# Summing the last dense expert slot straight into its output row tile

A Trainium2 kernel in raw Bass, reviewed for correctness before it was run.

## The reference

~~~python
import numpy as np
import jax
import jax.numpy as jnp
def _softmax(x, axis=-1):
    return jax.nn.softmax(x, axis=axis)
def _gelu(x):
    return jax.nn.gelu(x, approximate=True)
def _silu(x):
    return jax.nn.silu(x)
def _sigmoid(x):
    return jax.nn.sigmoid(x)
def _layernorm(x, axis=-1, eps=1e-05):
    m = jnp.mean(x, axis=axis, keepdims=True)
    v = jnp.var(x, axis=axis, keepdims=True)
    return (x - m) / jnp.sqrt(v + eps)
def _scatter_add(tgt, idx, src, axis=0):
    return tgt.at[idx].add(src)
def _segment_sum(src, seg, n):
    return jax.ops.segment_sum(src, seg, n)
kernel_name = 'mk_xattn_ffn_d1_seqx_r4_441925'
def setup_inputs(seed: int=0):
    np.random.seed(seed)
    _w = jnp.asarray
    def _rec_inputs():
        import jax
        import jax.numpy as jnp
        _rk = jax.random.key(seed)
        x = 7.22e-05 + 1 * jax.random.normal(jax.random.fold_in(_rk, 1), (2, 1024, 256), jnp.float32)
        _lenS = 1024 - jax.random.randint(jax.random.fold_in(_rk, 7), (2,), 0, max(1, 1024 // 4) + 1, jnp.int32)
        _lenS2 = 64 - jax.random.randint(jax.random.fold_in(_rk, 8), (2,), 0, max(1, 64 // 4) + 1, jnp.int32)
        _ctx_1024P = jax.random.normal(jax.random.fold_in(_rk, 11), (2, 16, 256), jnp.float32)
        _ctx_1024c = jax.random.dirichlet(jax.random.fold_in(_rk, 511), 0.3 * jnp.ones((16,), jnp.float32), (2, 64))
        _ctx_1024t = jnp.einsum('bsk,bkd->bsd', _ctx_1024c, _ctx_1024P)
        _ctx_1024t = _ctx_1024t * jax.lax.rsqrt(jnp.mean(jnp.square(_ctx_1024t)) + 1e-12) * 0.953939
        ctx_1024 = 4.13588e-05 + 0.999923 * (_ctx_1024t + 0.3 * jax.random.normal(jax.random.fold_in(_rk, 611), (2, 64, 256), jnp.float32))
        _validS = jnp.arange(1024)[None, :] < _lenS[:, None]
        _validS2 = jnp.arange(64)[None, :] < _lenS2[:, None]
        _causal = jnp.tril(jnp.ones((1024, 1024), dtype=bool))
        mask_BxSxS2_ik1 = jnp.where(jnp.broadcast_to(_validS2[:, None, :], (2, 1024, 64)), 1, 0).astype(jnp.int32)
        return (x, ctx_1024, mask_BxSxS2_ik1)
    x, ctx_1024, mask_BxSxS2_ik1 = _rec_inputs()
    def _L0_xattn_setup():
        import jax, jax.numpy as jnp
        import numpy as np
        N_HEADS = 16
        D_MODEL = 256
        D_K = D_MODEL // N_HEADS
        B, S = (4, 512)
        NEG_INF = -1000000000.0
        def _proj(x, W, b):
            y = jnp.einsum('bsd,ed->bse', x, W) + b
            Bx, Sx, _ = y.shape
            return y.reshape(Bx, Sx, N_HEADS, D_K).transpose(0, 2, 1, 3)
        key = jax.random.key(seed)
        ks = jax.random.split(key, 12)
        scale = 1.0 / np.sqrt(D_MODEL)
        inp = {'query': jax.random.normal(ks[0], (B, S, D_MODEL), jnp.float32), 'key': jax.random.normal(ks[1], (B, S, D_MODEL), jnp.float32), 'value': jax.random.normal(ks[2], (B, S, D_MODEL), jnp.float32), 'mask': jax.random.randint(ks[3], (B, S, S), 0, 2, jnp.int32), 'Wq': jax.random.normal(ks[4], (D_MODEL, D_MODEL), jnp.float32) * scale, 'bq': jnp.zeros((D_MODEL,), jnp.float32), 'Wk': jax.random.normal(ks[5], (D_MODEL, D_MODEL), jnp.float32) * scale, 'bk': jnp.zeros((D_MODEL,), jnp.float32), 'Wv': jax.random.normal(ks[6], (D_MODEL, D_MODEL), jnp.float32) * scale, 'bv': jnp.zeros((D_MODEL,), jnp.float32), 'Wo': jax.random.normal(ks[7], (D_MODEL, D_MODEL), jnp.float32) * scale, 'bo': jnp.zeros((D_MODEL,), jnp.float32)}
        return inp
    _L0_xattn_all = _L0_xattn_setup()
    _L0_xattn_in = {k: v for k, v in _L0_xattn_all.items() if k in ('Wq', 'bq', 'Wk', 'bk', 'Wv', 'bv', 'Wo', 'bo')}
    del _L0_xattn_all
    def _L0_ffn_setup():
        import jax, jax.numpy as jnp
        import numpy as np
        TAU = 1.0
        K_ROUTE = 3
        EPS = 1e-08
        def _route_combine_weights(x_addr, U, k, tau):
            z = x_addr @ U.T
            topv, topi = jax.lax.top_k(z, k)
            w = jax.nn.softmax(topv / (tau + EPS), axis=1)
            N, L = z.shape
            rows = jnp.arange(N)[:, None]
            return jnp.zeros((N, L), z.dtype).at[rows, topi].add(w)
        def _mixture(inp, C, W):
            L = W.shape[0]
            y = jnp.zeros((inp.shape[0], W.shape[1]), inp.dtype)
            for e in range(L):
                y = y + C[:, e:e + 1] * (inp @ W[e].T)
            return y
        key = jax.random.key(seed)
        ks = jax.random.split(key, 8)
        B, T, D_in, H, D_out, L, d_addr = (8, 2048, 256, 256, 256, 12, 64)
        def unit_rows(k, L_, d_):
            U = jax.random.normal(k, (L_, d_), dtype=jnp.float32)
            U = U - U.mean(axis=1, keepdims=True)
            return U / (jnp.linalg.norm(U, axis=1, keepdims=True) + EPS)
        def norm_tape(k, shape):
            W = jax.random.normal(k, shape, dtype=jnp.float32)
            n = jnp.sqrt(jnp.sum(W * W, axis=tuple(range(1, W.ndim)), keepdims=True)) + 1e-12
            return W / n
        x = jax.random.normal(ks[0], (B, T, D_in), dtype=jnp.float32)
        P_w = jax.random.normal(ks[1], (d_addr, D_in), dtype=jnp.float32) / np.sqrt(D_in)
        U1 = unit_rows(ks[2], L, d_addr)
        U2 = unit_rows(ks[3], L, d_addr)
        U3 = unit_rows(ks[4], L, d_addr)
        W1 = norm_tape(ks[5], (L, H, D_in))
        W2 = norm_tape(ks[6], (L, D_out, H))
        b2 = norm_tape(ks[7], (L, D_out))
        return {'x': x, 'P_w': P_w, 'U1': U1, 'U2': U2, 'U3': U3, 'W1': W1, 'W2': W2, 'b2': b2}
    _L0_ffn_all = _L0_ffn_setup()
    _L0_ffn_in = {k: v for k, v in _L0_ffn_all.items() if k in ('P_w', 'U1', 'U2', 'U3', 'W1', 'W2', 'b2')}
    del _L0_ffn_all
    return {'x': x, 'ctx_1024': ctx_1024, 'mask_BxSxS2_ik1': mask_BxSxS2_ik1, 'L0_xattn_Wq': _L0_xattn_in['Wq'], 'L0_xattn_bq': _L0_xattn_in['bq'], 'L0_xattn_Wk': _L0_xattn_in['Wk'], 'L0_xattn_bk': _L0_xattn_in['bk'], 'L0_xattn_Wv': _L0_xattn_in['Wv'], 'L0_xattn_bv': _L0_xattn_in['bv'], 'L0_xattn_Wo': _L0_xattn_in['Wo'], 'L0_xattn_bo': _L0_xattn_in['bo'], 'L0_ffn_P_w': _L0_ffn_in['P_w'], 'L0_ffn_U1': _L0_ffn_in['U1'], 'L0_ffn_U2': _L0_ffn_in['U2'], 'L0_ffn_U3': _L0_ffn_in['U3'], 'L0_ffn_W1': _L0_ffn_in['W1'], 'L0_ffn_W2': _L0_ffn_in['W2'], 'L0_ffn_b2': _L0_ffn_in['b2']}
def reference(x, ctx_1024, mask_BxSxS2_ik1, L0_xattn_Wq, L0_xattn_bq, L0_xattn_Wk, L0_xattn_bk, L0_xattn_Wv, L0_xattn_bv, L0_xattn_Wo, L0_xattn_bo, L0_ffn_P_w, L0_ffn_U1, L0_ffn_U2, L0_ffn_U3, L0_ffn_W1, L0_ffn_W2, L0_ffn_b2):
    import jax
    import jax.numpy as jnp
    def _L0_xattn_ref(query, key, value, mask, Wq, bq, Wk, bk, Wv, bv, Wo, bo):
        import jax, jax.numpy as jnp
        import numpy as np
        N_HEADS = 16
        D_MODEL = 256
        D_K = D_MODEL // N_HEADS
        B, S = (4, 512)
        NEG_INF = -1000000000.0
        def _proj(x, W, b):
            y = jnp.einsum('bsd,ed->bse', x, W) + b
            Bx, Sx, _ = y.shape
            return y.reshape(Bx, Sx, N_HEADS, D_K).transpose(0, 2, 1, 3)
        q = _proj(query, Wq, bq)
        k = _proj(key, Wk, bk)
        v = _proj(value, Wv, bv)
        scores = jnp.einsum('bhqd,bhkd->bhqk', q, k) / jnp.sqrt(jnp.float32(D_K))
        m = mask[:, None, :, :]
        scores = jnp.where(m == 0, jnp.float32(NEG_INF), scores)
        p_attn = jax.nn.softmax(scores, axis=-1)
        x = jnp.einsum('bhqk,bhkd->bhqd', p_attn, v)
        x = x.transpose(0, 2, 1, 3).reshape(query.shape[0], -1, D_MODEL)
        return jnp.einsum('bsd,ed->bse', x, Wo) + bo
    def _L0_ffn_ref(x, P_w, U1, U2, U3, W1, W2, b2):
        import jax, jax.numpy as jnp
        import numpy as np
        TAU = 1.0
        K_ROUTE = 3
        EPS = 1e-08
        def _route_combine_weights(x_addr, U, k, tau):
            z = x_addr @ U.T
            topv, topi = jax.lax.top_k(z, k)
            w = jax.nn.softmax(topv / (tau + EPS), axis=1)
            N, L = z.shape
            rows = jnp.arange(N)[:, None]
            return jnp.zeros((N, L), z.dtype).at[rows, topi].add(w)
        def _mixture(inp, C, W):
            L = W.shape[0]
            y = jnp.zeros((inp.shape[0], W.shape[1]), inp.dtype)
            for e in range(L):
                y = y + C[:, e:e + 1] * (inp @ W[e].T)
            return y
        B, T, D = x.shape
        xf = x.reshape(B * T, D)
        xa = xf @ P_w.T
        C1 = _route_combine_weights(xa, U1, K_ROUTE, TAU)
        C2 = _route_combine_weights(xa, U2, K_ROUTE, TAU)
        C3 = _route_combine_weights(xa, U3, K_ROUTE, TAU)
        h = jax.nn.gelu(_mixture(xf, C1, W1), approximate=False)
        y = _mixture(h, C2, W2) + C3 @ b2
        return y.reshape(B, T, -1)
    x = x + _L0_xattn_ref(_layernorm(x, axis=-1), ctx_1024, ctx_1024, mask_BxSxS2_ik1, L0_xattn_Wq, L0_xattn_bq, L0_xattn_Wk, L0_xattn_bk, L0_xattn_Wv, L0_xattn_bv, L0_xattn_Wo, L0_xattn_bo)
    x = x + _L0_ffn_ref(_layernorm(x, axis=-1), L0_ffn_P_w, L0_ffn_U1, L0_ffn_U2, L0_ffn_U3, L0_ffn_W1, L0_ffn_W2, L0_ffn_b2)
    return x
_drawn_inputs = setup_inputs
def setup_inputs(seed=0):
    import zlib
    import numpy as np
    out = dict(_drawn_inputs(seed))
    spreads = {'L0_xattn_bq': (0.0, 0.364),
     'L0_xattn_bk': (0.0, 0.8),
     'L0_xattn_bv': (0.0, 0.1),
     'L0_xattn_bo': (0.0, 0.1)}
    factors = {'L0_ffn_U1': 8.0, 'L0_ffn_U2': 8.0, 'L0_ffn_W1': 8.0, 'L0_ffn_W2': 8.0}
    for name, (base, spread) in spreads.items():
        noise = np.random.default_rng([zlib.crc32(name.encode()), seed]).standard_normal(out[name].shape)
        drawn = base * np.exp(spread * noise) if base else spread * noise
        out[name] = jnp.asarray(drawn.astype(out[name].dtype))
    for name, factor in factors.items():
        out[name] = (out[name] * factor).astype(out[name].dtype)
    return out
~~~

## The kernel before

This version passed the check below.

Parts that the change does not touch are left out, as marked.

~~~python
from contextlib import ExitStack
import concourse.bass as bass
from concourse import mybir
ALU = mybir.AluOpType
ACT = mybir.ActivationFunctionType
AX_X = mybir.AxisListType.X
F32 = mybir.dt.float32
F32R = mybir.dt.float32r
BF16 = mybir.dt.bfloat16
I32 = mybir.dt.int32
U32 = mybir.dt.uint32
P = 128
MASKED = -2.0 ** 99
LN_EPS = 1e-5
TOP_K = 3
def xattn_ffn_kernel(nc: bass.Bass, x, mask, ctx_t, wq_t, bq, wk_t, bk, wv_t, bv, wo_t, bo,
                     p_w, u_t, w1_t, w2_t, b2, out):
    BATCH, SEQ, D = x.shape
    KEYS = mask.shape[2]
    HEADS = 16
    DK = D // HEADS
    C = D // P
    TPB = SEQ // P
    T = BATCH * TPB
    EXPERTS = w1_t.shape[1]
    PAIRS = EXPERTS // 2
    ROUTES = 3 * EXPERTS
    HPC = P // DK
    HP = HEADS // 2
    VW = DK + 1
    CHUNKS = 2 * PAIRS
    RING = 3
    SCALE = float(DK) ** -0.5
    HPG = HPC // 2
    HALF = P // 2
    KBD = 7
    V_SET = KBD + 2 * BATCH
    SETUP = V_SET + 2
    ROW = 32
    SUMS = EXPERTS + 1
    BANK = (0, 1, 2, 3, 4, 6)
    assert 2 * KEYS == P and C == 2 and EXPERTS % 2 == 0
    S1, S = 8, 12
    AT, GATE, ROW_W = D, D + 1, D + 16
    REGION = (S + 1) * P
    ZERO_ROW = EXPERTS * REGION
    LISTED = (S1, S)
    BLOCKS = tuple((n * P * TOP_K + EXPERTS * (P - 1)) // P for n in LISTED)
    FIRST = (0, BLOCKS[0], BLOCKS[0] + BLOCKS[1])
    NOWHERE = 1 << 20
    assert (REGION // P) * EXPERTS <= 256
    LOADS, OUTS, HT, Y_BANK = 8, 8, 3, (3, 4, 6)
    BATCH_REGS, MORE_REGS = 24, 8
    PE_TAILS = (2, 6, 10)
    POOL_TAILS = tuple(t for t in range(S) if t not in PE_TAILS)
    TABLE = 15
    XS = 2
    HS, SUM_LOADS, TAIL_LOADS = 4, 4, 8
    EARLY = 8
    SLOTS = tuple((0, t) for t in range(S1, T)) + tuple((1, t) for t in range(S, T))
    DENSE = T - S1
    EARLY_SLOTS, MID = 2, 9
    EARLY_BANK = (7, 0, 1)
    TAIL_BANK = (5, 7)
    SENT = (8, 9, 10, 0, 1, 11, 2, 3, 4, 5, 6, 7)
    C3_AT = (10, 12, 14, 16, 19, 21, 23, 25, 28, 30, 32, 34, 37, 39, 41, 43)
    C3_SPLIT = (8, 17, 26, 35)
    ROUTE = ((0, 4), (4, 4), (S1, EARLY_SLOTS))
    FOUND, INDEXED, LESSENED, PLACED, SUMMED, WEIGHED, CHOSEN, STEPS = 1, 2, 3, 4, 5, 7, 8, 9
    DENSE_AT, BIAS_AT = S, S + len(SLOTS) - EARLY_SLOTS
    LATE_TOPS = BIAS_AT + T
    LATE_LESS, LATE_SUMMED, LATE_WEIGHED = 1, 2, 4
    RANKS_OF = (2, 3)
    with ExitStack() as ctx:
        def sb(name, shape, dt=F32):
            return ctx.enter_context(nc.sbuf_tensor(name, shape, dt))
        def sem(name):
            return ctx.enter_context(nc.semaphore(name))
        x_all = sb("x_all", [P, T, D])
        mask_all = sb("mask_all", [P, T, KEYS], I32)
        wk_sb = sb("wk_sb", [P, C, D])
# ... lines 82 to 101 left out
        with nc.sbuf_tensor("xd_0", [P, 2, 4, C, P], F32R) as xd_0:
# ... lines 103 to 110 left out
        with nc.sbuf_tensor("late_rows", [P, 2 * half_keys], F32) as late_rows:
            pass
        with nc.sbuf_tensor("xd_1", [P, 2, 2, C, P], F32R) as xd_1:
            pass
        kbd_hh = sb("kbd_hh", [P, BATCH, C, 2, HPG, KEYS], F32R)
        with nc.sbuf_tensor("xd_2", [P, 2, 2, C, P], F32R) as xd_2:
# ... lines 117 to 123 left out
        with nc.sbuf_tensor("below_xs_0", [P, EARLY, C, 2 * D], F32), \
                nc.sbuf_tensor("xs_0", [P, XS, TOP_K, ROW_W], F32) as xs_0:
            pass
        with nc.sbuf_tensor("below_xs_2", [P, EARLY + 2, C, 2 * D], F32), \
                nc.sbuf_tensor("xs_2", [P, XS, TOP_K, ROW_W], F32) as xs_2:
            pass
        w_h = sb("w_h", [P, CHUNKS, C, 2 * D], F32R)
        with nc.sbuf_tensor("below_xs_1", [P, EARLY, C, 2 * D], F32), \
                nc.sbuf_tensor("xs_1", [P, XS, TOP_K, ROW_W], F32) as xs_1:
            pass
        with nc.sbuf_tensor("below_xs_3", [P, EARLY + 2, C, 2 * D], F32), \
                nc.sbuf_tensor("xs_3", [P, XS, TOP_K, ROW_W], F32) as xs_3:
# ... lines 136 to 143 left out
        with nc.sbuf_tensor("bt", [P, 2, HT, C, P], F32R) as bt:
            pass
        with nc.sbuf_tensor("mid", [P, 2 * TOP_K * D], F32) as mid:
# ... lines 147 to 184 left out
        list_rows = [nc.dram_tensor(f"list_rows{i}", (ZERO_ROW + P, ROW_W), F32) for i in range(2)]
        y_token = [nc.dram_tensor(f"y_token{i}", (LISTED[i] * P * TOP_K, D), F32) for i in range(2)]
# ... lines 187 to 193 left out
        base += T * EXPERTS
        c_d = per_tile[:, base:base + len(SLOTS) * EXPERTS].bitcast(F32).rearrange("p (s e) -> p s e", s=len(SLOTS))
        base += len(SLOTS) * EXPERTS
        row_at = []
        for n in LISTED:
# ... lines 199 to 202 left out
        def xs(t):
            return xs_parts[t // XS][:, t % XS, :, :]
        stage_f = stage[:, :, :, :].rearrange("p r c n -> p (r c n)")
        prob_f, prob_tf, s_df = flat(prob), flat(prob_t), flat(s_d)
# ... lines 207 to 220 left out
        tail_in = [wide(stage_f, i) for i in range(4)] + sum_in
        assert len(block_in) == LOADS and len(y_out) == OUTS
        assert len(tail_in) == TAIL_LOADS and len(sum_in) == SUM_LOADS and len(hs_rows) == HS
        xd_h, xd_l = ([w[:, part, i, :, :] for w, n in ((xd_0, 4), (xd_1, 2), (xd_2, 2)) for i in range(n)]
                      for part in range(2))
# ... lines 226 to 232 left out
        lane, lane_row = consts[:, 48:49], consts[:, 49:50]
        row_end, row_count, blocks_of, block_end, region_left, ended = (
            consts[:, 64 + i * 16:64 + i * 16 + EXPERTS] for i in range(6))
        ended_left, ended_w = (consts[:, 160 + i * 16:160 + i * 16 + EXPERTS] for i in range(2))
        left = consts[:, 192:193]
        table_cols = consts[:, 256:256 + 3 * ROW]
        square = flat(wk_sb)[:, 0:EXPERTS * EXPERTS].rearrange("p (a b) -> p a b", a=EXPERTS)
        up_to = flat(wk_sb)[:, 160:160 + EXPERTS * EXPERTS].rearrange("p (a b) -> p a b", a=EXPERTS)
        int_row = bv_sb[:, :].bitcast(I32)
        end_row = [int_row[0:1, i * 16:i * 16 + EXPERTS] for i in range(2)]
        table_rows = [int_row[0:2, 32 + i * 64:32 + i * 64 + BLOCKS[i]] for i in range(2)]
        sum1 = [w[:, :, :].rearrange("p c t -> p (c t)") for w in xf_t]
        sum2 = [xn[:, :], xn_t[:, :, :].rearrange("p c t -> p (c t)")]
        h_in = a_n
        h = xf[:, :]
        banks = ctx.enter_context(nc.psum_tensor("banks", [P, 8, 512], F32))
        ps_s = banks[:, 0:2, :].rearrange("p b (h k) -> p (b h) k", k=KEYS)
        ps_pt = banks[:, 2:4, :].rearrange("p b n -> p (b n)").rearrange("p (j t) -> p j t", t=P)
        ps_v = banks[:, 4, 0:HP * 2 * VW]
        ps_x = halves(banks[:, 5, 0:D])
        ps_a = halves(banks[:, 6, 0:D])
        ps_o = banks[:, 6, 0:D]
        ps_q = halves(banks[:, 7, 0:D])
        ps_g = banks[:, 6, 0:C * ROUTES].rearrange("p (c r) -> p c r", c=C)
        def bank_of(slot, pair):
            return EARLY_BANK[(slot * PAIRS + pair) % len(EARLY_BANK)] if slot < EARLY_SLOTS else BANK[pair]
        def sums_of(slot):
            return sum1 if EARLY_SLOTS <= slot < DENSE else sum2
        ps_t = ps_x
        ps_yb = banks[:, 5, 0:D]
        LAST_Z = T - 3
        ps_z = [banks[:, 4, 384:384 + ROUTES], banks[:, 7, D + P:D + P + ROUTES]]
        ps_rank = [banks[:, b, at:at + n * EXPERTS].rearrange("p (t e) -> p t e", t=n)
                   for b, at, n in ((4, 448, 4), (7, 128, S))]
        ps_end = [banks[:, b, 448:448 + EXPERTS] for b in (4, 7)]
        ps_table = [banks[0:3 * ROW, b, 0:P] for b in (4, 7)]
        ps_c3 = banks[0:3 * ROW, 7, 0:P]
        def place_high_keys(engine, b, signal):
            engine.tensor_tensor(kbd_hh[:, b, :, :, :, :].rearrange("p c g h k -> p (c g) h k"),
                                 kt_hh[:, :, :, b * KEYS:(b + 1) * KEYS].rearrange("p c g k -> p (c g) k").unsqueeze(2)
                                 .to_broadcast([P, 2 * C, HPG, KEYS]),
                                 head_in[:, :].unsqueeze(1).unsqueeze(3).to_broadcast([P, 2 * C, HPG, KEYS]),
                                 ALU.mult).then_inc(signal, 1)
        def place_low_keys(engine, b, signal):
            engine.tensor_tensor(kbd_l[:, b, :, :, :],
                                 kt_l[:, :, b * KEYS:(b + 1) * KEYS].unsqueeze(2).to_broadcast([P, C, HPC, KEYS]),
                                 head_of[:, :].unsqueeze(1).unsqueeze(3).to_broadcast([P, C, HPC, KEYS]),
                                 ALU.mult).then_inc(signal, 1)
        def mask_keys(engine, b, signal):
            engine.wait_ge(mask_in[b], 16)
            engine.tensor_scalar(mask_bias[:, b * TPB:(b + 1) * TPB, :], mask_all[:, b * TPB:(b + 1) * TPB, :],
                                 0, MASKED, ALU.is_equal, ALU.mult).then_inc(signal, 1)
        x_in = [sem(f"x_in{i}") for i in range(4)]
        k_in, q_in, v_in, o_in, ffn_in = (sem(n) for n in ("k_in", "q_in", "v_in", "o_in", "ffn_in"))
        mask_in = [sem(f"mask_in{b}") for b in range(BATCH)]
# ... lines 288 to 340 left out
        c3t_done, c3t_copied = sem("c3t_done"), sem("c3t_copied")
        y_done, y_added = sem("y_done"), sem("y_added")
        pair_done, acc = sem("pair_done"), sem("acc")
        h_ready, ht_done = sem("h_ready"), sem("ht_done")
        h_hi, h_lo = sem("h_hi"), sem("h_lo")
# ... lines 346 to 352 left out
        def rings(first, last, i, ring):
            return len([n for n in range(first, last) if n % ring == i])
        def tail_count(t):
            return 16 * (rings(0, FIRST[2], t % TAIL_LOADS, LOADS) + t // TAIL_LOADS + 1)
        block = ctx.enter_context(nc.Block())
        @block.sync
        def _(sp):
            sp.dma_start(wk_sb[:, :, :], rows(wk_t)).then_inc(k_in, 16)
            sp.dma_start(x_all[:, 0:1, :], x_dram[0][:, 0:1, :]).then_inc(x_in[0], 16)
            sp.dma_start(wq_sb[:, :, :], rows(wq_t)).then_inc(q_in, 16)
            sp.dma_start(x_all[:, 1:2, :], x_dram[0][:, 1:2, :]).then_inc(x_in[1], 16)
            sp.dma_start(mask_all[:, 0:TPB, :], mask_dram[0]).then_inc(mask_in[0], 16)
            sp.dma_start(wv_sb[:, :, :], rows(wv_t)).then_inc(v_in, 16)
            sp.dma_start(bv_sb[:, :], bv.partition_broadcast(P)).then_inc(bv_in, 16)
            sp.dma_start(bo_sb[:, :], bo.partition_broadcast(P)).then_inc(bo_in, 16)
            sp.dma_start(x_all[:, 2:TPB, :], x_dram[0][:, 2:TPB, :]).then_inc(x_in[2], 16)
            sp.dma_start(wo_sb[:, :, :], rows(wo_t)).then_inc(o_in, 16)
            sp.dma_start(pw_sb[:, :], p_w).then_inc(ffn_in, 16)
# ... lines 371 to 373 left out
            sp.dma_start(mask_all[:, TPB:T, :], mask_dram[1]).then_inc(mask_in[1], 16)
            sp.dma_start(x_all[:, TPB:T, :], x_dram[1]).then_inc(x_in[3], 16)
            def load_weights(n):
                layer, pair = n // PAIRS, n % PAIRS
# ... lines 378 to 385 left out
            def values(row, most):
                return nc.values_load_multi_w_load_instructions(
                    row, engines=[mybir.EngineType.SP], min_val=0, max_val=most,
                    skip_runtime_bounds_check_because="the table holds no other values")[1]
# ... lines 390 to 398 left out
            def load_first_rows(i):
                j = len(first_rows[i])
                first_rows[i].extend(values(table_rows[i][0:1, j:min(j + BATCH_REGS, BLOCKS[i])], ZERO_ROW))
            def load_block(i, j):
                g = FIRST[i] + j
                if j == len(first_rows[i]):
                    load_first_rows(i)
                if j >= LOADS:
# ... lines 407 to 444 left out
            def store(t):
                sp.dma_start(out_dram[:, t // TPB, t % TPB, :], x_all[:, t, :]).then_inc(stored, 16)
            all_sent(1)
            for t in range(S + TAIL_LOADS):
# ... lines 449 to 455 left out
            for slot in range(DENSE, len(SLOTS)):
                sp.wait_ge(acc, SUMS * slot + SUMS)
                sp.wait_ge(y_added, T)
                store(SLOTS[slot][1])
            sp.wait_ge(stored, 16 * T)
        @block.gpsimd
        def _(pool):
# ... lines 463 to 490 left out
            def inverse_deviation2(t):
# ... lines 492 to 498 left out
                pool.tensor_scalar(shift2[:, :], mean_var2[:, 0:1], rstd2[:, 0:1], -1.0,
                                   ALU.mult, ALU.mult).then_inc(shift2_ready, 1)
            def add_output_bias(t):
                pool.wait_ge(xn_ready, t + 1)
                pool.tensor_tensor(x_all[:, t, :], x_all[:, t, :], bo_sb[:, :], ALU.add).then_inc(xb_ready, 1)
            def split_weights(n):
                pool.wait_ge(w_hi, n + 1)
# ... lines 506 to 645 left out
        def _(act):
# ... lines 647 to 687 left out
            def normalise2(t):
# ... lines 689 to 691 left out
                if t < S1:
                    nc.scalar.activation(xs(t)[:, :, 0:D], x_all[:, t:t + 1, :].to_broadcast([P, TOP_K, D]),
                                         ACT.Identity, bias=shift2[:, 0:1], scale=rstd2[:, 0:1]).then_inc(xf_ready, 1)
                else:
                    nc.scalar.activation(xf[:, :], x_all[:, t, :], ACT.Identity, bias=shift2[:, 0:1],
                                         scale=rstd2[:, 0:1]).then_inc(xf_ready, 1)
            def copy_xf(t):
                act.wait_ge(xft_done, t + 1)
                if t > 1:
                    act.wait_ge(z_done, t - 1)
                nc.scalar.activation(xf_t[t % 2][:, :, :], ps_t, ACT.Copy).then_inc(xf_copied, 1)
                if t >= S1:
                    if t == S1:
                        act.wait_ge(kbd_set, 3)
                        act.wait_ge(v_done, BATCH)
                    if t == S1 + 4:
                        act.wait_ge(s_done, S1)
                    nc.scalar.activation(xd_h[t - S1], ps_t, ACT.Copy).then_inc(xd_hi, 1)
            def copy_z(t):
                act.wait_ge(z_done, t + 1)
                if t == 0:
                    act.wait_ge(mask_set, 1)
                    act.wait_ge(setup_dve, KBD)
                nc.scalar.activation(z_all[:, t, :], ps_z[t // LAST_Z], ACT.Copy).then_inc(z_copied, 1)
            def first_pair(slot):
                layer, t = SLOTS[slot]
                sums = sums_of(slot)
                if slot > 0:
                    act.wait_ge(acc, SUMS * slot)
                else:
                    act.wait_ge(q_done, T)
                act.wait_ge(pair_done, PAIRS * slot + 1)
                if slot < EARLY_SLOTS:
                    act.wait_ge(route, STEPS * len(ROUTE))
                else:
                    act.wait_ge(dense_placed, 4)
                for e in range(2):
                    nc.scalar.activation(sums[e], banks[:, bank_of(slot, 0), e * D:(e + 1) * D], ACT.Copy,
                                         scale=c_d[:, slot, e:e + 1]).then_inc(acc, 1)
            def exponentials(n):
                act.wait_ge(route, STEPS * n + LESSENED)
                count = ROUTE[n][1]
                nc.scalar.activation(top_e[:, 0:count, :], top_d[:, 0:count, :], ACT.Exp).then_inc(e_ready, 1)
            act.wait_ge(consts_set, 6)
            nc.scalar.activation(ident_b[:, :], ident[:, :], ACT.Copy).then_inc(ident_b_set, 1)
            copy_xt(0)
            act.wait_ge(setup_dve, 3)
            for half in range(2):
                nc.scalar.activation(kt_hh[half * HALF:(half + 1) * HALF, :, 0, :].bitcast(F32R),
                                     kt[0:HALF, :, :], ACT.Copy).then_inc(kt_hh_set, 1)
            act.wait_ge(bq_in, 16)
            q_high(0)
            copy_xt(1)
            q_high(1)
            exp_scores(0)
            copy_xt(2)
            act.wait_ge(o_in, 16)
            nc.scalar.activation(wo_h[:, :, :], wo_sb[:, :, :], ACT.Copy).then_inc(wo_hi, 1)
            act.wait_ge(ffn_in, 80)
            act.wait_ge(consts_set, 10)
            for i in range(3):
                r = slice(i * ROW, i * ROW + EXPERTS)
                nc.scalar.activation(b2_hhl[r, :], b2_sb[r, :], ACT.Copy).then_inc(b2_hi, 1)
            copy_pt(0)
# ... lines 756 to 816 left out
            def gelu(t):
                slot = t - S1
                act.wait_ge(acc, SUMS * slot + SUMS)
                if t > S:
                    act.wait_ge(ht_done, t - S)
# ... lines 822 to 825 left out
            def gelu_rows(t):
# ... lines 827 to 835 left out
                else:
                    act.wait_ge(acc, SUMS * (t - S1) + SUMS)
                    src = h_early[t - S1] if t - S1 < EARLY_SLOTS else h_in[:, :]
                hs = hs_rows[n % HS]
# ... lines 840 to 900 left out
            for j in range(BLOCKS[1]):
# ... lines 902 to 906 left out
                if j - 1 in C3_AT:
                    copy_c3t(C3_AT.index(j - 1))
            for slot in range(MID, len(SLOTS)):
                first_pair(slot)
        @block.vector
        def _(dve):
            def statistics(t, parts, dst, done, ready, waited):
                dve.bn_stats(parts[:, :], x_all[:, t, :]).then_inc(done, 1)
                dve.wait_ge(done, t + 1)
                dve.memset(waited[:, :], 0.0)
# ... lines 917 to 924 left out
            def normalise1(t):
# ... lines 926 to 928 left out
                dve.tensor_scalar(xn[:, :], x_all[:, t, :], mean_var[:, 0:1], rstd[:, 0:1],
                                  ALU.subtract, ALU.mult).then_inc(xn_ready, 1)
            def q_low(t):
                dve.wait_ge(q_hi, 2 * t + 2)
# ... lines 933 to 949 left out
            def divide_by_sum(t):
# ... lines 951 to 956 left out
                dve.tensor_tensor(a_n[:, :].rearrange("p (h v) -> p h v", v=DK), pv[:, :, 0:DK],
                                  r_sum[:, :].unsqueeze(2).to_broadcast([P, HEADS, DK]),
                                  ALU.mult).then_inc(a_ready, 1)
            def a_low(t):
                dve.wait_ge(a_hi, t + 1)
# ... lines 962 to 964 left out
            def add_attention(t):
                dve.wait_ge(o_done, t + 1)
                dve.wait_ge(xb_ready, t + 1)
                dve.tensor_tensor(x_all[:, t, :], ps_o, x_all[:, t, :], ALU.add).then_inc(x2_ready, 1)
            def find_top(n):
                first, count = ROUTE[n]
# ... lines 971 to 992 left out
            def weigh_top(n):
# ... lines 994 to 1000 left out
                if first < S1:
                    for i in range(0, count, XS):
                        ins = dve.tensor_tensor(xs_parts[(first + i) // XS][:, :, :, GATE], e[:, i:i + XS, :],
                                                e_rec[:, i:i + XS].unsqueeze(2).to_broadcast([P, XS, TOP_K]), ALU.mult)
                    ins.then_inc(route, 1)
                else:
                    dve.tensor_tensor(top_d[:, 0:count, :], e, e_rec[:, 0:count].unsqueeze(2)
                                      .to_broadcast([P, count, TOP_K]), ALU.mult).then_inc(route, 1)
            def choose(i, count, signal, at):
                dve.wait_ge(signal, at)
# ... lines 1011 to 1019 left out
            def rows_of(i, first, count, l, signal, at):
                dve.wait_ge(rank_done, i + 1)
                dve.tensor_tensor(at_rank[:, 0:count, :, :], at_e[:, 0:count, :, :],
                                  ps_rank[l][:, 0:count, :].unsqueeze(3).to_broadcast([P, count, EXPERTS, TOP_K]),
                                  ALU.mult).then_inc(rank_used, 1)
                dve.wait_ge(signal, at)
                with nc.allow_low_precision(reason="whole numbers up to 256"):
# ... lines 1027 to 1040 left out
            def early_spread(n):
# ... lines 1042 to 1045 left out
                dve.tensor_tensor(at_rank[:, 0:count, :, :], at_e[:, 0:count, :, :],
                                  top_d[:, 0:count, :].unsqueeze(2).to_broadcast([P, count, EXPERTS, TOP_K]),
                                  ALU.mult).then_inc(route, 1)
                dve.wait_ge(route, STEPS * n + CHOSEN)
                dve.tensor_reduce(c_d[:, first - S1:first - S1 + count, :], at_rank[:, 0:count, :, :], AX_X,
                                  ALU.add).then_inc(route, 1)
            def xd_low(t):
# ... lines 1053 to 1066 left out
            def table_counts(i):
# ... lines 1068 to 1074 left out
                dve.tensor_tensor(square, up_to, blocks_of.unsqueeze(1).to_broadcast([P, EXPERTS, EXPERTS]),
                                  ALU.mult).then_inc(table, 1)
                dve.tensor_scalar(region_left, blocks_of, float(-P), float(REGION), ALU.mult,
                                  ALU.add).then_inc(table, 1)
                dve.wait_ge(table, at + 6)
                dve.tensor_reduce(block_end, square, AX_X, ALU.add).then_inc(table, 1)
            def table_places(i):
# ... lines 1082 to 1084 left out
                dve.wait_ge(table, at + 9)
                dve.tensor_tensor(ended_left, ended, region_left, ALU.mult).then_inc(table, 1)
                dve.tensor_tensor(ended_w, ended, w_step, ALU.mult).then_inc(table, 1)
                dve.wait_ge(table, at + 10)
                dve.tensor_reduce(left, ended_left, AX_X, ALU.add).then_inc(table, 1)
# ... lines 1090 to 1099 left out
                dve.wait_ge(w_hi, n + 1)
                dve.tensor_tensor(w_l[:, n, :, :], stage[:, n % RING, :, :], w_h[:, n, :, :].bitcast(F32),
                                  ALU.subtract).then_inc(w_split_late, 1)
            def sum_pair(slot, pair):
                layer, t = SLOTS[slot]
                sums = sums_of(slot)
                dve.wait_ge(pair_done, PAIRS * slot + pair + 1)
                for e in (2 * pair, 2 * pair + 1):
                    product = banks[:, bank_of(slot, pair), (e % 2) * D:(e % 2 + 1) * D]
                    dve.wait_ge(acc, SUMS * slot + (2 if pair == 1 else e - 1))
                    dve.scalar_tensor_tensor(out=sums[e % 2], in0=product, scalar=c_d[:, slot, e:e + 1],
                                             in1=sums[e % 2], op0=ALU.mult, op1=ALU.add).then_inc(acc, 1)
            def last_sum(slot):
                layer, t = SLOTS[slot]
                if slot < EARLY_SLOTS:
                    dve.wait_ge(pv_done, T)
                    dve.wait_ge(acc, SUMS * slot + EXPERTS)
                    dve.tensor_tensor(h_early[slot], sum2[0], sum2[1], ALU.add).then_inc(acc, 1)
                elif layer == 0:
                    if slot == EARLY_SLOTS:
                        dve.wait_ge(at_done, T)
                    elif t <= S:
                        dve.wait_ge(hs_ready, SENT.index(t - 1) + 1)
                    if t > S:
                        dve.wait_ge(h_ready, t - S)
                    dve.wait_ge(acc, SUMS * slot + EXPERTS)
                    dve.tensor_tensor(h_in[:, :], sum1[0], sum1[1], ALU.add).then_inc(acc, 1)
                else:
                    dve.wait_ge(acc, SUMS * slot + EXPERTS - 1)
                    dve.tensor_tensor(x_all[:, t, :], x_all[:, t, :], sum2[0], ALU.add).then_inc(d_half, 1)
                    dve.wait_ge(acc, SUMS * slot + EXPERTS)
                    dve.wait_ge(d_half, t - S + 1)
                    dve.tensor_tensor(x_all[:, t, :], x_all[:, t, :], sum2[1], ALU.add).then_inc(acc, 1)
            def sum_pairs(slot, pairs):
                for pair in pairs:
                    sum_pair(slot, pair)
                    if pair == PAIRS - 1:
                        last_sum(slot)
            dve.wait_ge(x_in[0], 16)
            stats1(0)
            normalise1(0)
            dve.wait_ge(ctx_in, 32)
            dve.tensor_copy(ctx_dup[:, :, :, :, :],
                            ctx_sb[:, :, :].rearrange("p c (b k) -> p (c b) k", b=BATCH).unsqueeze(2)
                            .to_broadcast([P, C * BATCH, 2, KEYS])).then_inc(setup_dve, 1)
            dve.wait_ge(x_in[1], 16)
            stats1(1)
            dve.wait_ge(kt_done, C)
            for c in range(C):
                dve.tensor_scalar(kt[:, c, :], banks[:, 0, c * P:(c + 1) * P], bk_sb[:, c:c + 1], SCALE,
                                  ALU.add, ALU.mult).then_inc(setup_dve, 1)
            dve.wait_ge(setup_dve, 3)
            dve.tensor_copy(kt_h[:, :, :].bitcast(F32R), kt[:, :, :]).then_inc(setup_dve, 1)
            dve.wait_ge(setup_dve, 4)
            dve.tensor_tensor(kt_l[:, :, :], kt[:, :, :], kt_h[:, :, :], ALU.subtract).then_inc(setup_dve, 1)
            for half in range(2):
                dve.tensor_copy(kt_hh[half * HALF:(half + 1) * HALF, :, 1, :].bitcast(F32R),
                                kt[HALF:P, :, :]).then_inc(kt_hh_set, 1)
            normalise1(1)
            mask_keys(dve, 0, setup_dve)
            dve.wait_ge(consts_set, 9)
# ... lines 1161 to 1275 left out
            def late_lessen():
                dve.wait_ge(late_found, len(finds))
                dve.tensor_tensor(late_w[:, :, :], late_top[:, :, 0:TOP_K],
                                  late_top[:, :, 0:1].to_broadcast([P, LATE_TOPS, TOP_K]), ALU.subtract).then_inc(late, 1)
# ... lines 1280 to 1284 left out
            def late_weights():
                dve.wait_ge(late, LATE_SUMMED + 1)
                dve.tensor_tensor(late_w[:, :, :], late_w[:, :, :],
                                  late_sum[:, 1, :].unsqueeze(2).to_broadcast([P, LATE_TOPS, TOP_K]),
                                  ALU.mult).then_inc(late, 1)
            def late_index(r, first, slot, count, at, signal):
                dve.wait_ge(late_found, found[slot])
# ... lines 1292 to 1302 left out
            def late_spread(dst, src, slot, count, signal, at):
                dve.wait_ge(late, LATE_WEIGHED)
                dve.wait_ge(signal, at)
                dve.tensor_tensor(dst[:, 0:count, :, :], src[:, 0:count, :, :],
                                  late_w[:, slot:slot + count, :].unsqueeze(2).to_broadcast([P, count, EXPERTS, TOP_K]),
                                  ALU.mult).then_inc(signal, 1)
            def rank_route(step):
                i = 2
# ... lines 1311 to 1319 left out
            def dense_route(step):
                if step < 3:
                    r, first, slot, count = finds[3 + step]
                    late_index(r, first, slot, count, slot - DENSE_AT, dense_placed if step == 2 else None)
                n = len(SLOTS) - EARLY_SLOTS
                if step == 3:
                    late_place(at_e, n, dense_placed, 1)
                if step == 4:
                    late_spread(at_rank, at_e, DENSE_AT, n, dense_placed, 2)
                if step == 5:
                    dve.wait_ge(dense_placed, 3)
                    dve.tensor_reduce(c_d[:, EARLY_SLOTS:len(SLOTS), :], at_rank[:, 0:n, :, :], AX_X,
                                      ALU.add).then_inc(dense_placed, 1)
            def bias_route(step):
# ... lines 1334 to 1355 left out
            def add_bias(t):
                dve.wait_ge(y_done, t + 1)
                dve.tensor_tensor(x_all[:, t, :], ps_yb, x_all[:, t, :], ALU.add).then_inc(y_added, 1)
            def sum_tail(t):
                if t in PE_TAILS:
# ... lines 1361 to 1363 left out
                else:
                    dve.wait_ge(y_whole, POOL_TAILS.index(t) + 1)
                    y = quarter(tail_in[t % TAIL_LOADS], 0)
                dve.tensor_tensor(x_all[:, t, :], y, x_all[:, t, :], ALU.add).then_inc(x_summed, 1)
            for j in range(BLOCKS[0]):
                block_low(j)
# ... lines 1370 to 1408 left out
            sum_pairs(6, range(4, PAIRS))
            sum_pairs(7, range(1, 3))
            sum_rows(7)
            sum_pairs(7, range(3, 4))
            h_low(14)
            sum_pairs(7, range(4, PAIRS))
            sum_pairs(8, range(1, 3))
            h_low(15)
            for pair in range(3, PAIRS):
                sum_pair(8, pair)
            block_low(FIRST[1])
            last_sum(8)
            for j in range(BLOCKS[1]):
                if j > 0:
                    block_low(FIRST[1] + j)
                if j < 7:
                    bias_route(j)
                if j - 1 in C3_SPLIT:
                    c3_low(C3_SPLIT.index(j - 1))
                if j - 3 in C3_AT:
                    add_bias(C3_AT.index(j - 3))
            sum_pairs(9, range(1, PAIRS))
            sum_pairs(10, range(1, 3))
            sum_tail(0)
            sum_pairs(10, range(3, 4))
            sum_tail(1)
            sum_pairs(10, range(4, PAIRS))
            sum_tail(2)
            sum_tail(3)
            sum_pairs(11, range(1, 2))
            sum_tail(4)
            sum_pairs(11, range(2, 3))
            sum_tail(5)
            sum_tail(6)
            sum_tail(7)
            sum_pairs(11, range(3, 4))
            sum_tail(8)
            sum_pairs(11, range(4, 5))
            for t in range(9, S):
                sum_tail(t)
            sum_pairs(11, range(5, PAIRS))
        @block.tensor
        def _(pe):
            def split_product(dst, left, right):
                (lh, ll), (rh, rl) = left, right
                terms = [(c, a, b) for c in range(C) for a, b in ((lh, rh), (ll, rh), (lh, rl))]
                for i, (c, a, b) in enumerate(terms):
                    ins = pe.matmul(dst, a(c), b(c), start=(i == 0), stop=(i == len(terms) - 1))
                return ins
            def whole(w):
                return lambda c: w[:, c, :]
            def keys_project(m):
                for c in range(C):
                    ins = pe.matmul(banks[:, 0, m * P:(m + 1) * P], wk_sb[:, c, m * P:(m + 1) * P],
                                    ctx_sb[:, c, :], start=(c == 0), stop=(c == C - 1))
# ... lines 1464 to 1562 left out
            def logits(t):
# ... lines 1564 to 1570 left out
                else:
                    pe.wait_ge(acc, SUMS + 8)
                for c in range(C):
                    ins = pe.matmul(ps_z[t // LAST_Z], xf_t[t % 2][:, c, :], router_w[:, c, :],
# ... lines 1575 to 1606 left out
            def early_pairs(first, last):
                for n in range(first, last):
# ... lines 1609 to 1616 left out
                    if n >= len(EARLY_BANK):
                        o = n - len(EARLY_BANK)
                        pe.wait_ge(acc, SUMS * (o // PAIRS) + 2 * (o % PAIRS) + 2)
                    split_product(banks[:, bank_of(slot, pair), :], [whole(part[slot]) for part in (xd_h, xd_l)],
                                  (lambda c: w_h[:, pair, c, :], lambda c: w_l[:, pair, c, :])).then_inc(pair_done, 1)
            pe.wait_ge(k_in, 16)
            pe.wait_ge(ctx_in, 32)
# ... lines 1624 to 1697 left out
            def transpose_block(i, j):
# ... lines 1699 to 1703 left out
                if g < 2:
                    pe.wait_ge(acc, SUMS + 2 * (4 + g) + 2)
                if i == 1 and j < HT:
                    pe.wait_ge(acc, SUMS * (MID - 1) + 2 * (g % HT) + 2)
                if g >= HT:
                    pe.wait_ge(block_lo, g - HT + 1)
# ... lines 1710 to 1713 left out
            def multiply_block(i, j):
# ... lines 1715 to 1723 left out
                if i == 1 and j < HT:
                    pe.wait_ge(acc, SUMS * (MID - 1) + 2 * (HT + g % HT) + 2)
                if g >= HT:
                    pe.wait_ge(block_out, g - HT + 1)
# ... lines 1728 to 1730 left out
            def expert_pairs(slot, pairs):
                layer, t = SLOTS[slot]
                left = [whole(part[t - S1]) for part in (xd_h, xd_l)]
                for pair in pairs:
# ... lines 1735 to 1741 left out
                    else:
                        pe.wait_ge(acc, SUMS * slot - SUMS + 2 * pair + 2)
                    n = layer * PAIRS + pair
                    split_product(banks[:, BANK[pair], :], left,
                                  (lambda c: w_h[:, n, c, :], lambda c: w_l[:, n, c, :])).then_inc(pair_done, 1)
            def transpose_h(t):
                pe.wait_ge(h_ready, t - S + 1)
# ... lines 1749 to 1762 left out
            def expert_bias(t):
                pe.wait_ge(c3t_copied, t + 1)
                if t > 0:
                    pe.wait_ge(y_added, t)
                else:
                    pe.wait_ge(h_lo, T - S)
                pe.matmul(ps_yb, c3_t[:, :], b2_hhl[:, :], start=True, stop=True).then_inc(y_done, 1)
            def add_rows(n):
                t = PE_TAILS[n]
                pe.wait_ge(rows_here[t % TAIL_LOADS], tail_count(t))
                if n == 0:
                    pe.wait_ge(y_added, T)
                if n == 1:
                    pe.wait_ge(c3t_copied, T)
# ... lines 1777 to 1842 left out
_INS = ["x", "mask", "ctx_t", "wq_t", "bq", "wk_t", "bk", "wv_t", "bv", "wo_t", "bo", "p_w", "u_t", "w1_t", "w2_t", "b2"]
_OUTS = [((2, 1024, 256), "float32")]
def kernel(x, ctx_1024, mask_BxSxS2_ik1, L0_xattn_Wq, L0_xattn_bq, L0_xattn_Wk, L0_xattn_bk, L0_xattn_Wv,
# ... lines 1846 to 1867 left out
    for name in _INS:
        a = _np.ascontiguousarray(laid_out[name])
        arrays[f"in_{name}_dram"] = a
        args.append(nc.dram_tensor(f"in_{name}_dram", a.shape, _mybir.dt.from_np(a.dtype), kind="ExternalInput").ap())
    for i, (shape, dtype) in enumerate(_OUTS):
        dt = _mybir.dt.from_np(_np.dtype(dtype))
        args.append(nc.dram_tensor(f"out_{i}_dram", shape, dt, kind="ExternalOutput").ap())
# ... lines 1875 to 1878 left out
~~~

## The change

The last dense slot, layer two of token tile 15, used to gather its even experts in a scratch tile and its odd experts in another, then add both to `x_all` in two steps. Now the even experts accumulate directly onto `x_all[:, 15, :]`: the Vector engine starts the chain with `first_into_x`, and the Scalar engine starts only the odd chain in `sum2[1]`. This removes one addition from the tail of the kernel and lets the Vector engine start the slot itself. The `acc` semaphore keeps thirteen increments per slot, so waits elsewhere keep their values.

~~~diff
--- before.py
+++ after.py
@@ -256,8 +256,10 @@
         ps_g = banks[:, 6, 0:C * ROUTES].rearrange("p (c r) -> p c r", c=C)
         def bank_of(slot, pair):
             return EARLY_BANK[(slot * PAIRS + pair) % len(EARLY_BANK)] if slot < EARLY_SLOTS else BANK[pair]
         def sums_of(slot):
+            if slot == len(SLOTS) - 1:
+                return x_all[:, SLOTS[slot][1], :], sum2[1]
             return sum1 if EARLY_SLOTS <= slot < DENSE else sum2
         ps_t = ps_x
         ps_yb = banks[:, 5, 0:D]
         LAST_Z = T - 3
@@ -715,18 +717,20 @@
                 nc.scalar.activation(z_all[:, t, :], ps_z[t // LAST_Z], ACT.Copy).then_inc(z_copied, 1)
             def first_pair(slot):
                 layer, t = SLOTS[slot]
                 sums = sums_of(slot)
-                if slot > 0:
+                if slot == len(SLOTS) - 1:
+                    act.wait_ge(acc, SUMS * slot + 1)
+                elif slot > 0:
                     act.wait_ge(acc, SUMS * slot)
                 else:
                     act.wait_ge(q_done, T)
                 act.wait_ge(pair_done, PAIRS * slot + 1)
                 if slot < EARLY_SLOTS:
                     act.wait_ge(route, STEPS * len(ROUTE))
                 else:
                     act.wait_ge(dense_placed, 4)
-                for e in range(2):
+                for e in ((1,) if slot == len(SLOTS) - 1 else (0, 1)):
                     nc.scalar.activation(sums[e], banks[:, bank_of(slot, 0), e * D:(e + 1) * D], ACT.Copy,
                                          scale=c_d[:, slot, e:e + 1]).then_inc(acc, 1)
             def exponentials(n):
                 act.wait_ge(route, STEPS * n + LESSENED)
@@ -1123,14 +1127,24 @@
                     if t > S:
                         dve.wait_ge(h_ready, t - S)
                     dve.wait_ge(acc, SUMS * slot + EXPERTS)
                     dve.tensor_tensor(h_in[:, :], sum1[0], sum1[1], ALU.add).then_inc(acc, 1)
+                elif slot == len(SLOTS) - 1:
+                    dve.wait_ge(acc, SUMS * slot + EXPERTS)
+                    dve.tensor_tensor(x_all[:, t, :], x_all[:, t, :], sum2[1], ALU.add).then_inc(acc, 1)
                 else:
                     dve.wait_ge(acc, SUMS * slot + EXPERTS - 1)
                     dve.tensor_tensor(x_all[:, t, :], x_all[:, t, :], sum2[0], ALU.add).then_inc(d_half, 1)
                     dve.wait_ge(acc, SUMS * slot + EXPERTS)
                     dve.wait_ge(d_half, t - S + 1)
                     dve.tensor_tensor(x_all[:, t, :], x_all[:, t, :], sum2[1], ALU.add).then_inc(acc, 1)
+            def first_into_x():
+                slot = len(SLOTS) - 1
+                x_t = x_all[:, SLOTS[slot][1], :]
+                dve.wait_ge(pair_done, PAIRS * slot + 1)
+                dve.wait_ge(y_added, T)
+                dve.scalar_tensor_tensor(out=x_t, in0=banks[:, bank_of(slot, 0), 0:D], scalar=c_d[:, slot, 0:1],
+                                         in1=x_t, op0=ALU.mult, op1=ALU.add).then_inc(acc, 1)
             def sum_pairs(slot, pairs):
                 for pair in pairs:
                     sum_pair(slot, pair)
                     if pair == PAIRS - 1:
@@ -1432,8 +1446,9 @@
             sum_tail(0)
             sum_pairs(10, range(3, 4))
             sum_tail(1)
             sum_pairs(10, range(4, PAIRS))
+            first_into_x()
             sum_tail(2)
             sum_tail(3)
             sum_pairs(11, range(1, 2))
             sum_tail(4)
~~~

## The check

The check is the build for the chip, then a run in the instruction-level simulator with its race detector on. The run must end, and the outputs must be finite and agree with the reference within bounds. The ways it can end:

A. it passes
B. a data race: two accesses to the same memory (SBUF, PSUM or DRAM) that nothing orders, a PSUM bank conflict among them
C. a semaphore race: a wait that different increments can meet, or an increment or clear that is not ordered with a wait and can change what the wait sees
D. deadlock or hang: instructions wait on each other for ever, whether the build finds the cycle, the simulator stops, or the run times out
E. NaN or inf turns up in an output or on the way
F. wrong values: finite, but they differ from the reference by more than the check allows
G. a read of memory that was never written or still holds another tile's data, or an access out of bounds
H. the build refuses the kernel: no space, an operand or instruction that the hardware rules do not allow, or a check of the builder such as low-precision accumulation
I. the chip stops the program with an error

## The review, before the run

`T` is 16, `EXPERTS` 12, `PAIRS` 6 and `SUMS` 13. `SLOTS` has twelve entries, and the last is slot 11 = (1, 15). `acc` stands at 143 when slot 10 ends.

**Counts on `acc`.**
- `first_into_x` raises it to 144.
- ACT's `first_pair(11)` waits for `SUMS * slot + 1` = 144 and issues only e = 1, giving 145.
- `sum_pair(11, 1)` waits for 145 for both experts. The five pairs add ten, giving 155.
- `last_sum(11)` waits for 155 and makes it 156, which is what SP needs before `store(15)`.
- After expert e the count is 143 + e + 1. A wait of 143 + e - 1 therefore means expert e - 2, the previous writer of the same sum, has finished.

**Ambiguous increments on `acc`.** `first_into_x` does not wait on `acc`. It follows `last_sum(10)` on the same engine queue, so 143 and 144 come in order. ACT adds only after 144, and DVE's next increment waits for 145. SP's wait for 143 and PE's highest wait here, 130 + 12 = 142, cannot be met by anything else.

**`x_all[:, 15, :]`.**
- The earlier writer is `add_bias(15)`. `BLOCKS[1]` is 6132 // 128 = 47, so j reaches 46, and j - 3 = 43 is the last entry of `C3_AT`. The call therefore runs before `first_into_x`.
- `dve.wait_ge(y_added, T)` orders its completion. The Trainium skill's VectorE page says the pipeline drain alone does not make a same-engine read-after-write safe, so a wait or an explicit drain has to cover this pair, and this wait is present.
- Each later update in the chain has its `acc` wait.
- `sum_tail` touches only t < 12, and the stores of tiles 12 to 14 read other columns.

**`sum2[1]`.** ACT overwrites it after 144, hence after `last_sum(10)` has read it. Slot 11 no longer uses `sum2[0]`.

**PSUM bank 0.** DVE reads columns 0:256 and ACT reads 256:512. The Trainium skill's PSUM page counts two engines reading one bank and quadrant as a collision even at disjoint columns. ACT's wait for 144 puts its read after DVE's read completes. PE's write is closed by `pair_done` at 67. The tail products use banks 5 and 7.

**`c_d`.** `first_into_x` has no direct wait on `dense_placed`. DVE wrote `c_d` itself. Many earlier DVE waits on `acc` also follow ACT increments issued after `act.wait_ge(dense_placed, 4)`.

**Deadlock.** DVE now waits for `pair_done` 67 before `sum_tail(2)`; it used to wait first for 68, after `sum_tail(3)`. PE's pair 0 of slot 11 needs only `acc` at 132, which is `first_pair(10)`, and pairs 1 to 5 need at most 142. All of these precede `first_into_x` on DVE, and ACT depends on nothing later.

A cycle would need PE to run `add_rows(2)` before pair 0 of slot 11, with that call held for `sum_tail(2)` to free its bank. PE's final order is not shown. DVE consumes tail 10 only after pair 4 of slot 11, so such a placement is unlikely. This early wait deserves the least trust.

**`d_half`.** It loses its fourth increment. The visible waits ask for 1 to 3 in slots 8 to 10, and slot 11 no longer waits on it.

**Operands.** Output, `in0` and `in1` are [128, 256] fp32. One tensor input is in PSUM and one in SBUF, in place, as `sum_pair` already does. `sums_of` returning a tuple indexes like the list.

**Values.** Expert 0 is columns 0:D of pair 0 with `c_d[:, 11, 0:1]`. Every expert is added once and x once. Only fp32 rounding order differs.

Chances: A 92%, B 2%, C 1.5%, D 2.5%, E 0.3%, F 1%, G 0.2%, H 0.4%, I 0.1%.

Forecast: A

## The result

The version passed the check.

## An earlier try

An earlier version of this change failed with a data race:

~~~text
PsumBankConflict: PSUM bank conflict (core 0): DVE READ(banks) and the earlier Activation READ(banks) both use PSUM bank 0, partitions 0-31, and nothing orders them: the earlier instruction is Activation instruction #497 and engine DVE is only synchronized with Activation instructions through #496. Two engines may not access one 2048-byte PSUM bank within the same 32-partition quadrant at the same time, reads included and whether or not their bytes overlap (here partitions 0-127 on Activation and 0-127 on DVE): the bank is one single-ported RAM per partition and the hardware does not arbitrate. On trn2 the NEFF runs to completion and NRT reports TRAINIUM_NC_ERROR_TYPE_PSUM_COLLISION (NRT_EXEC_COMPLETED_WITH_ERR, code 1004), a colliding read can return corrupted data and a colliding Activation or DVE write is mostly dropped; measured for every pairing of a PE write, an Activation read or write and a DVE read or write in one block, clean across quadrants and across banks. Order the two with a semaphore wait, or put them on different banks. (neuron-cc's scheduler fences such pairs, in a pass concourse does not run; Tile serializes the accesses to each PSUM bank.)
[cut]
~~~

From that version to this one:

~~~diff
--- before.py
+++ after.py
@@ -712,19 +712,21 @@
             def copy_z(t):
                 act.wait_ge(z_done, t + 1)
                 if t == 0:
                     act.wait_ge(mask_set, 1)
                     act.wait_ge(setup_dve, KBD)
                 nc.scalar.activation(z_all[:, t, :], ps_z[t // LAST_Z], ACT.Copy).then_inc(z_copied, 1)
             def first_pair(slot):
                 layer, t = SLOTS[slot]
                 sums = sums_of(slot)
-                if slot > 0:
+                if slot == len(SLOTS) - 1:
+                    act.wait_ge(acc, SUMS * slot + 1)
+                elif slot > 0:
                     act.wait_ge(acc, SUMS * slot)
                 else:
                     act.wait_ge(q_done, T)
                 act.wait_ge(pair_done, PAIRS * slot + 1)
                 if slot < EARLY_SLOTS:
                     act.wait_ge(route, STEPS * len(ROUTE))
                 else:
                     act.wait_ge(dense_placed, 4)
                 for e in ((1,) if slot == len(SLOTS) - 1 else (0, 1)):
~~~

## Which parts matter

Each of these was run through the same check:

- the change without its part at lines 719 to 719 (from `if slot > 0:`) of the kernel before: failed with a data race ("PsumBankConflict: PSUM bank conflict (core 0): DVE READ(banks) and the earlier Activation READ(banks) both use PSUM bank 0, partitions 0-31, and nothing orders them: the earlier instruction is Activation instruction #497 and engine DVE is only synchronized with Activation instructions through #496. Two engines may not access one 2048-byte PSUM bank within the same 32-partition quadrant at the same time, reads included and whether or not their bytes overlap (here partitions 0-127 on Activation and 0-127 on DVE): the bank is one single-ported RAM per parti")
- the change without its part at lines 1127 to 1127 (from `else:`) of the kernel before: passed the check

## Why

The riskiest place is PSUM bank 0 at the start of slot 11, because that slot is now opened by two engines. `first_into_x` reads columns 0:256 on the Vector engine. `first_pair(11)` reads columns 256:512 on the Scalar engine. Both wait for `pair_done` at 6 * 11 + 1 = 67, so that wait cannot put one read before the other.

The order comes from `act.wait_ge(acc, SUMS * slot + 1)`, which is 144. `last_sum(10)` leaves `acc` at 143, and only `first_into_x` can add the next one. The Scalar engine therefore starts its read after the Vector read has completed.

The small slip is the old wait, `SUMS * slot` = 143. Slot 10's last addition satisfies it, so both reads of bank 0 become free together. The earlier try and the run without the part at line 719 both failed this way: "DVE READ(banks) and the earlier Activation READ(banks) both use PSUM bank 0". The two reads share no byte, and the race was still reported, because the rule goes by bank and 32-partition quadrant. The message, which is cut as printed, names that bank conflict and, in the part shown, nothing else.

The counts after that hold by arithmetic. The Scalar engine's single copy makes 145. `sum_pair(11, 1)` waits for 145 for experts 2 and 3. For later experts, `e - 1` asks that expert e - 2, the previous writer of the same accumulator, has finished. The ten experts of pairs 1 to 5 reach 155. `last_sum(11)` waits for 155 and makes it 156, the value SP waits for before the store.

The row tile `x_all[:, 15, :]` is written by `add_bias(15)` before the chain starts. `BLOCKS[1]` is 47, so j reaches 46 and `j - 3 in C3_AT` meets 43. `dve.wait_ge(y_added, T)` then orders that write before the in-place read in `first_into_x`. Dropping that wait was not run, and other waits may cover it.

PE's wait for slot 11 is `SUMS * slot - SUMS + 2 * pair + 2`, from 132 to 142. Slot 10's sums meet all of these before `first_into_x` can start on the Vector engine, since `last_sum(10)` ahead of it waits for 142. PE's own final order is left out, so the pass, not the reading, closes the question of a hang.

The other run is harder to read. Without the new `elif` branch in `last_sum`, slot 11 falls into the `else` branch. Its waits can still be met: 154, then 155 and `d_half` at 4. That branch adds `sum2[0]` to the row tile, and slot 11 no longer writes `sum2[0]`. In the lines printed, `sum2[0]` last holds the even sum of slot 10, which is tile 14, so tile 15 should gain a term that does not belong to it. The run passed.

So the check does not need that branch. Two explanations fit: the bounds let the extra term through on 128 of 2048 rows, or a left-out line changes `xn` first. Neither the bounds nor that line is printed. By reading, the branch is still what keeps the stale sum out. The pass alone is therefore weak evidence for the exact values of tile 15; those rest on the count that every expert is added once.

## On a chip

The Trainium skill's PSUM page says that colliding reads of one bank and quadrant mostly return wrong data and raise an error on trn2, so the wait for 144 matters there too. The increment sits on the reading instruction `scalar_tensor_tensor`, which by that page fires on completion. Whether the earlier start of slot 11 shortens the tail on a chip rests on nothing shown.

## The review in hindsight

The forecast was right. The deciding step was the entry on PSUM bank 0, which counted disjoint columns as a collision and closed it with "ACT's wait for 144 puts its read after DVE's read completes." The run without that wait failed on exactly that bank. The exact counts on `acc` also stand, from 143 to 156.

The review put its least trust in the early wait on `pair_done` before `sum_tail(2)`. The pass shows that this place does not hang in the simulator. The runs show that the fragile line was the Scalar engine's new wait, which the review had already checked. One thing it could not know is that the check also passes without the new branch in `last_sum`; its view of the values rested on the count under "Values".

## What to carry to other kernels

When work that one engine did is split between two, look again at each PSUM bank both now read: disjoint columns and a shared "data ready" wait do not order the two reads. Give the second engine a wait that only the first engine's completed instruction can meet, and recount the semaphore to the end of the slot. When a scratch accumulator drops out of a chain, follow every later reader of it by hand: a run above passed with a path that, in the lines printed, adds the old contents.
